# A change to a kernel

A Trainium2 kernel in Tile for eight cores. Each change is traced through the code before it is run; then its result is given, and at the end why.

## The inputs

From the reference program:

~~~python
kernel_name = 'mk_prb_d2_jaxref_r4_139f95'
~~~

The reference program's inputs, by name, type and shape, before any split over the cores:

~~~text
L0_attn_x: bfloat16 [4, 1024, 256]
L0_attn_W_qkv: bfloat16 [256, 768]
L0_attn_b_qkv: bfloat16 [768]
L0_attn_W_out: bfloat16 [256, 256]
L0_attn_b_out: bfloat16 [256]
L0_ffn_Wq: bfloat16 [256, 256]
L0_ffn_routers: bfloat16 [255, 256]
L0_ffn_leaf_keys: bfloat16 [256, 256]
L0_ffn_leaf_values: bfloat16 [256, 256]
L0_ffn_Wout_w: bfloat16 [256, 256]
L0_ffn_Wout_b: bfloat16 [256]
L1_attn_W_kqv: bfloat16 [256, 768]
L1_attn_b_kqv: bfloat16 [768]
L1_attn_W_o: bfloat16 [256, 256]
L1_attn_b_o: bfloat16 [256]
L1_ffn_router_w: bfloat16 [256, 8]
L1_ffn_gate_w: bfloat16 [8, 256, 256]
L1_ffn_up_w: bfloat16 [8, 256, 256]
L1_ffn_down_w: bfloat16 [8, 256, 256]
L1_ffn_shared_gate_w: bfloat16 [256, 512]
L1_ffn_shared_up_w: bfloat16 [256, 512]
L1_ffn_shared_down_w: bfloat16 [512, 256]
~~~

## The kernel

This version passes the check below.

~~~python
import ml_dtypes
import numpy as np
from concourse import mybir, bass
from concourse.libnrt import PhysicalAddress, get_dma_mask_from_physical, logical_to_physical_core_id
F32 = mybir.dt.float32
BF = mybir.dt.bfloat16
ACT = mybir.ActivationFunctionType
ALU = mybir.AluOpType
AX = mybir.AxisListType
POOL = mybir.EngineType.Pool
def input_shard_spec():
    return {"L0_attn_x": (("core_a", "core_b"), None, None)}
def _bf(a):
    return np.ascontiguousarray(a).astype(ml_dtypes.bfloat16)
def _phys(arm, rank):
    lg = arm.logical - arm.logical % 8 + rank
    return logical_to_physical_core_id(lg, arm.node_id_4, trn_type="TRN2")
def kernel(tc, ins, outs):
    nc = tc.nc
    out = outs[0]
    I = {k: v for k, v in ins.items()}
    par = nc.sync.partition_id() & 1
    kap = np.arange(128)
    mask_np = np.zeros((2, 128, 2, 128), np.float32)
    for p in range(2):
        for q in range(2):
            mask_np[p, :, q] = ((2 * kap + q)[:, None] <= (2 * kap + p)[None, :])
    sel_np = np.zeros((128, 4), np.float32)
    for r in range(4):
        sel_np[32 * r + 16, r] = 1.0
    pm_np = np.zeros((128, 2), np.float32)
    for m in range(2):
        pm_np[:, m] = ((kap // 16) % 2 == m)
    big = 2.0 ** 60
    ap_np = np.zeros((128, 16, 32), np.float32)
    bp_np = np.zeros((128, 16, 32), np.float32)
    ng_np = np.zeros((128, 4), np.float32)
    for t in range(128):
        ap_np[t, :, 16 + t % 8] = 1.0
        bp_np[t, :, 16:24] = -big
        bp_np[t, :, 16 + t % 8] = 0.0
    for r in range(4):
        for a in range(4):
            ng_np[32 * r + a, a] = -1.0
    s4_np = np.zeros((128, 32), np.float32)
    for p_ in range(128):
        s4_np[p_, 4 * (p_ // 16) + (p_ % 16) // 4] = 1.0
    m4_np = (kap[:, None] % 4 == np.arange(4)[None, :]).astype(np.float32)
    cons_np = np.concatenate([np.eye(128), s4_np, m4_np, ng_np, sel_np, pm_np, ap_np[:, 0, 16:32], bp_np[:, 0, 16:32]], 1)
    d_con = nc.inline_tensor(_bf(cons_np), "c_con")
    d_mask = nc.inline_tensor(_bf(mask_np), "c_mask")
    d_cT = nc.dram_tensor("cT_scratch", [2, 8, 256], BF, kind="Internal")
    from contextlib import ExitStack
    with ExitStack() as es:
        P = es.enter_context
        cp = P(tc.sbuf_pool(name="const", bufs=1))
        wk = P(tc.sbuf_pool(name="work", bufs=2))
        def ct(shape, dt, name):
            return cp.tile(shape, dt, name=name)
        con = ct([128, 206], BF, "con")
        nc.scalar.dma_start(out=con[:], in_=d_con[:, :])
        xt = ct([128, 4, 256], BF, "xt")
        gat = [ct([128, 4, 2, 2, 256], BF, f"gat{h}") for h in range(2)]
        for h in range(2):
            for b in range(4):
                (nc.vector if 4 * h + b >= 5 else nc.gpsimd).memset(gat[h][:, b], 0.0)
        xv = I["L0_attn_x"][:, :, :].rearrange("o (j i q) d -> q i (o j) d", q=2, i=128)
        for h in range(2):
            nc.sync.dma_start(out=xt[:, 2 * h:2 * h + 2], in_=xv[bass.ds(par, 1), :, 2 * h:2 * h + 2].rearrange("o i j d -> (o i) j d"))
        ident = con[:, 0:128]
        sel4 = con[:, 128:160]
        m4 = con[:, 160:164]
        negd = con[:, 164:168]
        sel = con[:, 168:172]
        pmb = con[:, 172:174]
        def load_w(name, cols, kb, eng):
            t = ct([128, kb, cols], BF, "w_" + name)
            eng.dma_start(out=t[:], in_=I[name][:, :].rearrange("(k p) c -> p k c", p=128))
            return t
        rout = ct([128, 2, 256], BF, "rout")
        nc.vector.memset(rout[:, 1, :], 0.0)
        nc.scalar.dma_start(out=rout[:, 0, :], in_=I["L0_ffn_routers"][0:128, :])
        nc.scalar.dma_start(out=rout[0:127, 1, :], in_=I["L0_ffn_routers"][128:255, :])
        Wq = load_w("L0_ffn_Wq", 256, 2, nc.scalar)
        Wqkv = load_w("L0_attn_W_qkv", 768, 2, nc.sync)
        bqkv = ct([1, 768], BF, "bqkv")
        nc.scalar.dma_start(out=bqkv[:], in_=I["L0_attn_b_qkv"][:].rearrange("(o n) -> o n", o=1))
        lval = load_w("L0_ffn_leaf_values", 256, 2, nc.sync)
        Wow = load_w("L0_ffn_Wout_w", 256, 2, nc.sync)
        WoutP = ct([128, 4, 256], BF, "WoutP")
        for c in range(2):
            nc.sync.dma_start(out=WoutP[64 * c:64 * c + 64], in_=I["L0_attn_W_out"][:, :].rearrange("(q p) c -> p q c", p=64))
        bo0 = ct([128, 256], BF, "bo0")
        nc.sync.dma_start(out=bo0[:], in_=I["L0_attn_b_out"][:].rearrange("(o n) -> o n", o=1).broadcast_to([128, 256]))
        bo1 = ct([128, 256], BF, "bo1")
        nc.sync.dma_start(out=bo1[:], in_=I["L0_ffn_Wout_b"][:].rearrange("(o n) -> o n", o=1).broadcast_to([128, 256]))
        Wkqv = load_w("L1_attn_W_kqv", 768, 2, nc.sync)
        bkqv = ct([128, 6], BF, "bkqv")
        nc.sync.dma_start(out=bkqv[:], in_=I["L1_attn_b_kqv"][:].rearrange("(m p) -> p m", p=128))
        bk, bv = bkqv[:, 0:2], bkqv[:, 4:6]
        mask = ct([128, 2, 128], BF, "mask")
        nc.sync.dma_start(out=mask[:], in_=d_mask[bass.ds(par, 1), :, :, :].rearrange("o p q c -> (o p) q c"))
        rw = load_w("L1_ffn_router_w", 8, 2, nc.sync)
        sgw = load_w("L1_ffn_shared_gate_w", 512, 2, nc.sync)
        suw = load_w("L1_ffn_shared_up_w", 512, 2, nc.sync)
        sdw = load_w("L1_ffn_shared_down_w", 256, 4, nc.sync)
        gw, uw, dw = [], [], []
        for e in range(8):
            for lst, nm in ((gw, "L1_ffn_gate_w"), (uw, "L1_ffn_up_w"), (dw, "L1_ffn_down_w")):
                t = ct([128, 2, 256], BF, f"{nm}_{e}")
                nc.sync.dma_start(out=t[:], in_=I[nm][e, :, :].rearrange("(k p) c -> p k c", p=128))
                lst.append(t)
        Wo = ct([128, 4, 256], BF, "Wo")
        wo_v = I["L1_attn_W_o"][:, :].rearrange("(m r v d) c -> r d m v c", m=2, r=4, v=2)
        bo = ct([1, 256], BF, "bo")
        nc.sync.dma_start(out=bo[:], in_=I["L1_attn_b_o"][:].rearrange("(o n) -> o n", o=1))
        WoN = load_w("L1_attn_W_o", 256, 2, nc.sync)
        halfneg = ct([128, 4], F32, "halfneg")
        nc.vector.memset(halfneg[:], -0.5)
        ones = ct([1, 128], BF, "ones")
        nc.vector.memset(ones[:], 1.0)
        zrow = ct([1, 512], BF, "zrow")
        nc.vector.memset(zrow[:], 0.0)
        An, Bn, Vn, mxp = [], [], [], []
        for i in range(2):
            for lst, nm, c0 in ((An, "An", 174), (Bn, "Bn", 190)):
                t = ct([128, 16, 32], BF, f"{nm}{i}")
                nc.vector.tensor_copy(t[:, :, 16:32], con[:, c0:c0 + 16].unsqueeze(1).broadcast_to([128, 16, 16]))
                lst.append(t)
            t = ct([128, 16, 32], BF, f"Vn{i}")
            nc.vector.memset(t[:], 0.0)
            nc.vector.memset(t[:, :, 16:17], 1.0)
            Vn.append(t)
            t = ct([128, 4, 32], BF, f"mx{i}")
            nc.vector.memset(t[:], 0.0)
            mxp.append(t)
        pm = ct([128, 2], F32, "pm")
        nc.vector.tensor_copy(pm[:], pmb)
        nc.vector.memset(Wo[:], 0.0)
        for r in range(4):
            for m in range(2):
                nc.sync.dma_start(out=Wo[32 * r:32 * r + 16, 2 * m:2 * m + 2, :], in_=wo_v[r, :, m])
        x1 = ct([128, 4, 256], F32, "x1")
        xnT = ct([128, 4, 2, 128], BF, "xnT")
        x1T = [ct([128, 2, 256], BF, f"x1T{h}") for h in range(2)]
        xall = [ct([128, 2, 2, 256], BF, f"xall{h}") for h in range(2)]
        KT = [ct([128, 2, 4, 128], BF, f"KT{h}") for h in range(2)]
        QE = [ct([128, 2, 2, 256], BF, f"QE{h}") for h in range(2)]
        V = [ct([128, 4, 16, 32], BF, f"V{h}") for h in range(2)]
        res = [ct([128, 2, 256], BF, f"res{h}") for h in range(2)]
        On = [ct([128, 4, 256], BF, f"Onh{h}") for h in range(2)]
        lall = ct([128, 2, 4, 8], F32, "lall")
        cc = P(tc.collective(replica_groups=[list(range(8))], sems=4,
                             shared_outs=[t[:] for t in xall] + [t[:] for t in gat]))
        def layernorm(src, dst, tiles, nm):
            n = len(tiles)
            st = wk.tile([128, n, 6], F32, name="st" + nm, tag="st")
            mv = wk.tile([128, n, 2], F32, name="mv" + nm, tag="mv")
            rs = wk.tile([128, n], F32, name="rs" + nm, tag="rs")
            ve = wk.tile([128, n], F32, name="ve" + nm, tag="ve")
            for a, j in enumerate(tiles):
                nc.vector.bn_stats(st[:, a, :], src[:, j, :])
                nc.vector.bn_aggr(mv[:, a, :], st[:, a, :])
            nc.vector.tensor_scalar(ve[:], mv[:, :, 1], 1e-5, None, ALU.add)
            nc.gpsimd.tensor_tensor(rs[:], ve[:], halfneg[:, 0:n], ALU.pow)
            for a, j in enumerate(tiles):
                nc.vector.tensor_scalar(dst[:, a, :], src[:, j, :], mv[:, a, 0:1], rs[:, a:a + 1],
                                        ALU.subtract, ALU.mult)
        psum = P(tc.psum_pool(name="psum", bufs=1))
        def s_unit():
            return psum.tile([128, 2, 512], F32, name="S", tag="S", bufs=2)
        def pt(shape, dt, name, tag):
            return psum.tile(shape, dt, name=name, tag=tag)
        alt = [0]
        def galt():
            alt[0] += 1
            return "GA" if alt[0] % 2 else "GB"
        def transposed(src, nm, tag):
            t = pt([128, 2, 256], BF, "tp" + nm, tag)
            for a in range(2):
                for b in range(2):
                    nc.tensor.transpose(t[:, b, a * 128:(a + 1) * 128], src[:, a, b * 128:(b + 1) * 128], ident)
            s = ct([128, 2, 256], BF, "T" + nm)
            nc.scalar.copy(s[:], t[:])
            return s
        def fold(lt, rhs, nm, tag):
            o = ct([128, 2, 256], BF, nm)
            gp = pt([128, 2, 256], F32, "f" + nm, tag)
            for a in range(2):
                for k in range(2):
                    nc.tensor.matmul(gp[:, a, :], lt[:, k, a * 128:(a + 1) * 128], rhs[:, k, :], start=(k == 0), stop=(k == 1))
            nc.scalar.copy(o[:], gp[:])
            return o
        wv = Wqkv[:].rearrange("p k (h c) -> p k h c", c=48)
        bv3 = bqkv[:].rearrange("o (h c) -> o h c", c=48)
        def l0_ln(H):
            xn = wk.tile([128, 2, 256], BF, name="xn", tag="xn")
            layernorm(xt, xn, [2 * H, 2 * H + 1], "a")
            return xn
        def l0_xt(H, a, xn, gt):
            j = 2 * H + a
            tp = pt([128, 2, 128], BF, "xtp", gt())
            for k in range(2):
                nc.tensor.transpose(tp[:, k, :], xn[:, a, k * 128:(k + 1) * 128], ident)
            nc.scalar.copy(xnT[:, j], tp[:])
        def l0_gate(H, a, gt, g):
            j = 2 * H + a
            zp = pt([128, 256], F32, "zp", gt())
            for k in range(2):
                nc.tensor.matmul(zp[:], xnT[:, j, k, :], FV["G"][:, k, :], start=(k == 0), stop=(k == 1))
            nc.scalar.activation(g[:, a], zp[:], ACT.Tanh, scale=0.5)
        def l0_qkv(H, a, gt):
            j = 2 * H + a
            XT = []
            for n3, dst in enumerate((An[a], Bn[a], Vn[a])):
                qp = pt([128, 16, 16], F32, "qp", gt())
                c0 = 16 * n3
                for k in range(2):
                    nc.tensor.matmul(qp[:], xnT[:, j, k, :], wv[:, k, :, c0:c0 + 16], start=(k == 0), stop=False)
                nc.tensor.matmul(qp[:], ones[:], bv3[:, :, c0:c0 + 16], start=False, stop=True)
                nc.scalar.copy(dst[:, :, 0:16], qp[:])
                T = wk.tile([128, 32, 16], BF, name=f"XT{n3}", tag=f"XT{n3}")
                nc.vector.transpose(T[:].rearrange("p t h -> p h t"), dst[:])
                XT.append(T[:].rearrange("p t h -> p (t h)"))
            return XT
        def l0_max(H, a, XT, gt):
            AT, BT, VT = XT
            mx = mxp[a]
            Vg = wk.tile([128, 4, 4, 32], BF, name="Vg", tag="Vg")
            for rp in range(2):
                S1 = s_unit()
                for tb in range(4):
                    for c in range(2):
                        cs = slice(128 * tb + 64 * c, 128 * tb + 64 * c + 64)
                        for q in range(2):
                            r = 2 * rp + q
                            nc.tensor.matmul(S1[64 * c:64 * c + 64, q, 64 * tb:64 * tb + 64], AT[32 * r:32 * r + 32, cs],
                                             BT[32 * r:32 * r + 32, cs], start=True, stop=True, tile_position=(32 * r, 64 * c))
                for tb in range(4):
                    for q in range(2):
                        r = 2 * rp + q
                        nc.tensor.matmul(S1[:, q, 256 + 32 * tb:288 + 32 * tb], VT[32 * r:32 * r + 32, 128 * tb:128 * tb + 128],
                                         ident[32 * r:32 * r + 32, 32 * r:32 * r + 32], start=True, stop=True, tile_position=(32 * r, 0))
                with nc.allow_low_precision("bf16 row max"):
                    nc.vector.tensor_reduce(mx[:, 2 * rp:2 * rp + 2, 0:4], S1[:, :, 0:256].rearrange("p r (b c) -> p r b c", c=64), AX.X, ALU.max)
                nc.scalar.copy(Vg[:, 2 * rp:2 * rp + 2], S1[:, :, 256:384].rearrange("p r (b c) -> p r b c", c=32))
            mtp = pt([128, 128], BF, "mtp", gt())
            nc.tensor.transpose(mtp[:], mx[:].rearrange("p r c -> p (r c)"), ident)
            mxT = wk.tile([128, 128], BF, name="mxT", tag="mxT")
            nc.vector.tensor_copy(mxT[:], mtp[:])
            return Vg, mxT
        def l0_exp(H, a, XT, mxT):
            AT, BT, VT = XT
            Pm = wk.tile([128, 4, 4, 128], BF, name="Pm", tag="Pm")
            for rp in range(2):
                S2 = s_unit()[:].rearrange("p r (b c) -> p r b c", c=128)
                for tb in range(4):
                    cs = slice(128 * tb, 128 * tb + 128)
                    for q in range(2):
                        r = 2 * rp + q
                        nc.tensor.matmul(S2[:, q, tb, :], BT[32 * r:32 * r + 32, cs], AT[32 * r:32 * r + 32, cs],
                                         start=True, stop=False, tile_position=(32 * r, 0))
                    for q in range(2):
                        r = 2 * rp + q
                        nc.tensor.matmul(S2[:, q, tb, :], negd[32 * r:32 * r + 32, tb:tb + 1].broadcast_to([32, 128]),
                                         mxT[32 * r:32 * r + 32, :], start=False, stop=True, tile_position=(32 * r, 0))
                nc.scalar.activation(Pm[:, 2 * rp:2 * rp + 2], S2, ACT.Exp, scale=0.25)
            return Pm
        def l0_tree(H, th):
            f = wk.tile([128, 2, 256, 2], F32, name="f", tag="f", bufs=1)
            nc.vector.tensor_scalar(f[:, :, :, 1], th[:], 0.5, 0.5, ALU.mult, ALU.add)
            nc.vector.tensor_scalar(f[:, :, :, 0], th[:], -0.5, 0.5, ALU.mult, ALU.add)
            def outer(nm, n, k, lo, hi, dt=F32):
                o = wk.tile([128, 2, n * k], dt, name=nm, tag=nm)
                nc.vector.tensor_tensor(o[:].rearrange("p a (n k) -> p a n k", k=k), lo.unsqueeze(3).broadcast_to([128, 2, n, k]), hi, ALU.mult)
                return o
            def lev(l):
                return f[:, :, (1 << l) - 1:(2 << l) - 1, :]
            def flat(l):
                return lev(l).rearrange("p a n b -> p a (n b)")
            P67 = outer("P67", 128, 2, flat(6), lev(7))
            P45 = outer("P45", 32, 2, flat(4), lev(5))
            P23 = outer("P23", 8, 2, flat(2), lev(3))
            P01 = outer("P01", 2, 2, flat(0), lev(1))
            P47 = outer("P47", 64, 4, P45[:], P67[:].rearrange("p a (n k) -> p a n k", k=4))
            P03 = outer("P03", 4, 4, P01[:], P23[:].rearrange("p a (n k) -> p a n k", k=4))
            return outer("lpb", 16, 16, P03[:], P47[:].rearrange("p a (n k) -> p a n k", k=16), BF)
        def l0_lpt(H, lpb, gt):
            lpT = wk.tile([128, 2, 2, 128], BF, name="lpT", tag="lpT")
            ltp = pt([128, 2, 2, 128], BF, "ltp", gt())
            for a in range(2):
                for k in range(2):
                    nc.tensor.transpose(ltp[:, a, k, :], lpb[:, a, k * 128:(k + 1) * 128], ident)
            nc.scalar.copy(lpT[:], ltp[:])
            return lpT
        def l0_back(H, a, Pm, Vg, lpT):
            j = 2 * H + a
            O0 = pt([128, 4, 4, 32], F32, "O0", "O")
            for r in range(4):
                for tb in range(4):
                    nc.tensor.matmul(O0[:, r, tb, 0:17], Pm[:, r, tb, :], Vg[:, r, tb, 0:17], start=True, stop=True)
            R0 = wk.tile([128, 16], F32, name="R0", tag="R0")
            nc.vector.reciprocal(R0[:].rearrange("p (r b) -> p r b", r=4), O0[:, :, :, 16])
            R4 = wk.tile([128, 16, 4], F32, name="R4", tag="R4")
            nc.vector.tensor_tensor(R4[:], R0[:].unsqueeze(2).broadcast_to([128, 16, 4]), m4.unsqueeze(1).broadcast_to([128, 16, 4]), ALU.mult)
            On4 = wk.tile([128, 16, 4, 16], BF, name="On4", tag="On4")
            for c in range(2):
                gs = slice(8 * c, 8 * c + 8)
                nc.vector.tensor_tensor(On4[:, gs], O0[:].rearrange("p r b d -> p (r b) d")[:, gs, 0:16].unsqueeze(2).broadcast_to([128, 8, 4, 16]),
                                        R4[:, gs].unsqueeze(3).broadcast_to([128, 8, 4, 16]), ALU.mult)
            CT = pt([128, 8, 32], F32, "CT", "O")
            for g8 in range(8):
                for c in range(2):
                    nc.tensor.matmul(CT[64 * c:64 * c + 64, g8, :], On4[:, 8 * c + g8].rearrange("p h d -> p (h d)"), sel4, start=True, stop=True,
                                     tile_position=(0, 64 * c))
            cT = wk.tile([128, 64, 4], BF, name="cT", tag="cT")
            nc.scalar.copy(cT[:].rearrange("p t h -> p (t h)"), CT[:].rearrange("p b c -> p (b c)"))
            apt = s_unit()
            aps = [apt[:, 0, 0:256], apt[:, 1, 0:256]]
            for k in range(2):
                for c in range(2):
                    nc.tensor.matmul(aps[c][64 * c:64 * c + 64, :], lpT[:, a, k, 64 * c:64 * c + 64], FV["Vp"][:, k, :], start=(k == 0), stop=False,
                                     tile_position=(0, 64 * c))
            for hq in range(4):
                for c in range(2):
                    nc.tensor.matmul(aps[c][64 * c:64 * c + 64, :], cT[64 * c:64 * c + 64, :, hq], WoutP[64 * c:64 * c + 64, hq, :],
                                     start=False, stop=(hq == 3), tile_position=(64 * c, 64 * c))
            for c in range(2):
                nc.vector.tensor_tensor(x1[64 * c:64 * c + 64, j, :], aps[c][64 * c:64 * c + 64, :], xb[64 * c:64 * c + 64, j, :], ALU.add)
        def l0_end(H, gt):
            xm = wk.tile([128, 2, 256], BF, name="xm", tag="xm")
            layernorm(x1, xm, [2 * H, 2 * H + 1], "b")
            for a in range(2):
                tp = pt([128, 2, 128], BF, "xtp2", gt())
                for k in range(2):
                    nc.tensor.transpose(tp[:, k, :], xm[:, a, k * 128:(k + 1) * 128], ident)
                nc.scalar.copy(x1T[H][:, :, a * 128:(a + 1) * 128], tp[:])
            for arm in tc.SwitchCoreId([POOL], n=512):
                r = arm.logical % 8
                me = int(arm) % 128
                nsem = 0
                for peer in (r, r ^ 1):
                    ph = _phys(arm, peer)
                    pa = PhysicalAddress.from_phys(ph)
                    mk = get_dma_mask_from_physical(me, ph)
                    cc.remote_dma(xall[H][:, r % 2], x1T[H][:], remote_sem=cc.sems[H], pid=pa.pnc,
                                  routing_id=pa.rid, dma_engine_mask=mk)
                    nsem += bin(get_dma_mask_from_physical(ph, me)).count("1")
                cc.wait_inc(cc.sems[H], nsem, acquire=[xall[H][:]])
        FV = {}
        def prep_gate():
            rT = transposed(rout, "rT", "GA")
            FV["G"] = fold(Wq, rT, "G", "O")
        def prep_leaf():
            lT = transposed(lval, "lT", "GA")
            wT = transposed(Wow, "wT", "O")
            FV["Vp"] = fold(lT, wT, "Vp", "GA")
        def layer0(H, xn, gt, first):
            l0_xt(H, 0, xn, gt)
            XT0 = l0_qkv(H, 0, gt)
            if first:
                prep_gate()
            l0_xt(H, 1, xn, gt)
            th = wk.tile([128, 2, 256], F32, name="th0", tag="th0")
            for a in range(2):
                l0_gate(H, a, gt, th)
            V0, m0 = l0_max(H, 0, XT0, gt)
            lpb = l0_tree(H, th)
            XT1 = l0_qkv(H, 1, gt)
            P0 = l0_exp(H, 0, XT0, m0)
            if first:
                prep_leaf()
            V1, m1 = l0_max(H, 1, XT1, gt)
            lpT = l0_lpt(H, lpb, gt)
            P1 = l0_exp(H, 1, XT1, m1)
            l0_back(H, 0, P0, V0, lpT)
            l0_back(H, 1, P1, V1, lpT)
            l0_end(H, gt)
        def l1_kv(H, gt):
            for i in range(4):
                l1_kv_piece(H, i, gt)
        def l1_kv_piece(H, i, gt):
            if i < 2:
                m = i
                kp = pt([128, 512], F32, "kp", gt())
                for k in range(2):
                    nc.tensor.matmul(kp[:], Wkqv[:, k, m * 128:(m + 1) * 128], xall[H][:, :, k, :], start=(k == 0), stop=(k == 1))
                nc.scalar.activation(KT[H][:, m].rearrange("p (c q) i -> p q c i", q=2), kp[:].rearrange("p (q c i) -> p q c i", q=2, c=2), ACT.Identity, bias=bk[:, m:m + 1])
            else:
                vp = pt([128, 2, 256], F32, "vp", gt())
                for c in range(2):
                    kb = 2 * (i - 2) + c
                    for k in range(2):
                        nc.tensor.matmul(vp[:, c], xall[H][:, c, k, 128 * (i - 2):128 * (i - 2) + 128], Wkqv[:, k, 512:768], start=(k == 0), stop=(k == 1))
                nc.scalar.copy(V[H][:, 2 * (i - 2):2 * (i - 2) + 2, :, 0:16], vp[:].rearrange("p c (h d) -> p c h d", d=16))
        bqf = ct([128, 2], F32, "bqf")
        def l1_q(H, gt):
            for m in range(2):
                qp = pt([128, 256], F32, "qp1", gt())
                for k in range(2):
                    nc.tensor.matmul(qp[:], Wkqv[:, k, 256 + m * 128:256 + (m + 1) * 128], x1T[H][:, k, :], start=(k == 0), stop=(k == 1))
                for v in range(2):
                    nc.vector.tensor_scalar(QE[H][:, m, v], qp[:], bqf[:, m:m + 1], pm[:, v:v + 1], ALU.add, ALU.mult)
        cbcs = [None, None]
        def l1_router(H, gt):
            l1_router_b(H, l1_router_a(H, gt), gt)
        def l1_router_a(H, gt):
            comb = wk.tile([128, 2, 8], BF, name="comb", tag="comb")
            for a in range(2):
                lp = pt([128, 8], F32, "lp", gt())
                for k in range(2):
                    nc.tensor.matmul(lp[:], x1T[H][:, k, a * 128:(a + 1) * 128], rw[:, k, :], start=(k == 0), stop=(k == 1))
                lg = wk.tile([128, 8], F32, name="lg", tag="lg")
                nc.vector.tensor_copy(lg[:], lp[:])
                t8 = wk.tile([128, 8], F32, name="t8", tag="t8")
                nc.vector.max(t8[:], lg[:])
                ng = wk.tile([128, 1], F32, name="ng", tag="ng")
                nc.vector.tensor_scalar(ng[:], t8[:, 0:1], -1.0, None, ALU.mult)
                ex = wk.tile([128, 8], F32, name="ex", tag="ex")
                sm = wk.tile([128, 1], F32, name="sm1", tag="sm1")
                nc.scalar.activation(ex[:], lg[:], ACT.Exp, bias=ng[:], accum_out=sm[:])
                nc.vector.reciprocal(sm[:], sm[:])
                nc.vector.scalar_tensor_tensor(ex[:], lg[:], t8[:, 1:2], ex[:], ALU.is_ge, ALU.mult)
                nc.vector.tensor_scalar(comb[:, a, :], ex[:], sm[:], None, ALU.mult)
            return comb
        def l1_router_b(H, comb, gt):
            ctp = pt([8, 256], BF, "ctp1", gt())
            for a in range(2):
                nc.tensor.transpose(ctp[:, a * 128:(a + 1) * 128], comb[:, a, :], ident)
            cTs = wk.tile([8, 256], BF, name="cTs", tag="cTs")
            nc.vector.tensor_copy(cTs[:], ctp[:])
            nc.sync.dma_start(out=d_cT[H], in_=cTs[:])
            cbc = wk.tile([128, 8, 256], BF, name="cbc", tag="cbc")
            nc.sync.dma_start(out=cbc[:], in_=d_cT[H].unsqueeze(0).broadcast_to([128, 8, 256]))
            cbcs[H] = cbc
        Ys = [None, None]
        blocks = [[(sgw, suw, None, sdw, f, f) for f in range(4)] +
                  [(gw[e], uw[e], e, dw[e], f, f) for e in range(8) for f in range(2)] for _ in range(2)]
        xs_c = {}
        def start_y(H):
            Ys[H] = pt([128, 2, 256], F32, "Y", "Y")
            nc.tensor.matmul(Ys[H][:], zrow[:, 0:128], zrow[:], start=True, stop=False)
        pend = []
        def moe_up(H, gt):
            gwt, uwt, e, dwt, fb, kd = blocks[H].pop(0)
            xu = x1T[H]
            if e is not None:
                if (H, e) not in xs_c:
                    xs = wk.tile([128, 2, 256], BF, name="xs", tag="xs", bufs=4)
                    nc.gpsimd.tensor_tensor(xs[:], x1T[H][:], cbcs[H][:, e, :].unsqueeze(1).broadcast_to([128, 2, 256]), ALU.mult)
                    xs_c[H, e] = xs
                xu = xs_c[H, e]
            gu = pt([128, 2, 256], F32, "gu", gt())
            for k in range(2):
                nc.tensor.matmul(gu[:, 0, :], gwt[:, k, fb * 128:(fb + 1) * 128], x1T[H][:, k, :], start=(k == 0), stop=(k == 1))
            for k in range(2):
                nc.tensor.matmul(gu[:, 1, :], uwt[:, k, fb * 128:(fb + 1) * 128], xu[:, k, :], start=(k == 0), stop=(k == 1))
            th = wk.tile([128, 256], BF, name="th", tag="th", bufs=4)
            nc.scalar.activation(th[:], gu[:, 0, :], ACT.Tanh, scale=0.5)
            sg = wk.tile([128, 256], BF, name="sg", tag="sg", bufs=4)
            nc.vector.scalar_tensor_tensor(sg[:], th[:], 1.0, gu[:, 0, :], ALU.add, ALU.mult)
            hh = wk.tile([128, 256], BF, name="hh", tag="hh", bufs=4)
            nc.vector.scalar_tensor_tensor(hh[:], gu[:, 1, :], 0.5, sg[:], ALU.mult, ALU.mult)
            pend.append((H, hh, dwt, kd))
        def moe_down():
            H, hh, dwt, kd = pend.pop(0)
            if Ys[H] is None:
                start_y(H)
            for a in range(2):
                nc.tensor.matmul(Ys[H][:, a, :], hh[:, a * 128:(a + 1) * 128], dwt[:, kd, :], start=False, stop=False)
        def units_of(H):
            prs = [(H, 0), (H, 2)] + ([(0, 0), (0, 2)] if H else [])
            return [(H, u, n, KH, kk, rp, 128 if (KH == H and kk) else 0, n == len(prs) - 1)
                    for u in range(4) for n, (KH, kk) in enumerate(prs) for rp in range(2)]
        def emit_s(st):
            H, u, n, KH, kk, rp, q0, last = st
            m, v = u // 2, u % 2
            S = s_unit()[:].rearrange("p r (c q) -> p r c q", c=2)
            for c in range(2):
                for q in range(2):
                    r = 2 * rp + q
                    nc.tensor.matmul(S[:, q, c, q0:256], KT[KH][32 * r:32 * r + 32, m, kk + c],
                                     QE[H][32 * r:32 * r + 32, m, v, q0:256], start=True, stop=True, tile_position=(32 * r, 0))
            Pt = wk.tile([128, 2, 512], BF, name="Pt", tag="Pt", bufs=5)
            Pa = Pt[:].rearrange("p r (c q) -> p r c q", c=2)
            nc.scalar.activation(Pa[:, :, :, q0:256], S[:, :, :, q0:256], ACT.Exp, scale=0.25, bias=shift[:])
            if KH == H:
                pv = Pa[:, :, :, q0:q0 + 128]
                nc.vector.tensor_tensor(pv, pv, mask[:].unsqueeze(1).broadcast_to([128, 2, 2, 128]), ALU.mult)
            return Pa
        Os = {}
        def emit_av(st, Pas):
            H, u, n, KH, kk, rp, q0, last = st
            m, v = u // 2, u % 2
            if n == 0:
                Os[H, u] = pt([128, 256], F32, "O", "O")
            O = Os[H, u]
            for c in range(2):
                qc = q0
                for r in range(4):
                    nc.tensor.matmul(O[32 * r:32 * r + 32, qc:256], V[KH][:, kk + c, 8 * m + 2 * r + v, :],
                                     Pas[r // 2][:, r % 2, c, qc:256], start=(n == 0 and c == 0), stop=(last and c == 1), tile_position=(0, 32 * r))
        def norm(H, u):
            OT = wk.tile([128, 8, 32], F32, name="OT", tag="OT")
            nc.vector.transpose(OT[:].rearrange("p b d -> p (b d)"), Os[H, u][:])
            nc.gpsimd.tensor_copy(lall[:, H, u], OT[:, :, 16])
            R = wk.tile([128, 8], F32, name="R", tag="R")
            nc.vector.reciprocal(R[:], OT[:, :, 16])
            Nb = wk.tile([128, 8, 32], BF, name="Nb", tag="Nb")
            nc.vector.tensor_tensor(Nb[:], OT[:], R[:].unsqueeze(2).broadcast_to([128, 8, 32]), ALU.mult)
            nc.vector.transpose(On[H][:, u], Nb[:].rearrange("p b d -> p (b d)"))
        def finish(H):
            Y = Ys[H]
            for u in range(4):
                for a in range(2):
                    nc.tensor.matmul(Y[:, a, :], On[H][:, u, a * 128:(a + 1) * 128], Wo[:, u, :], start=False, stop=False)
            nc.tensor.matmul(Y[:], zrow[:, 0:128], zrow[:], start=False, stop=True)
            for a in range(2):
                nc.vector.tensor_tensor(res[H][:, a, :], Y[:, a, :], x1b[:, 2 * H + a, :], ALU.add)
            for arm in tc.SwitchCoreId([POOL], n=512):
                r = arm.logical % 8
                me = int(arm) % 128
                ph = _phys(arm, 0)
                pa = PhysicalAddress.from_phys(ph)
                mk = get_dma_mask_from_physical(me, ph)
                for a in range(2):
                    cc.remote_dma(gat[H][:, r // 2, a, r % 2], res[H][:, a], remote_sem=cc.sems[2 + H], pid=pa.pnc,
                                  routing_id=pa.rid, dma_engine_mask=mk)
                if r == 0:
                    n = sum(2 * bin(get_dma_mask_from_physical(_phys(arm, q), me)).count("1") for q in range(8))
                    cc.wait_inc(cc.sems[2 + H], n, acquire=[gat[H][:]])
            ov = out[:, :, :].rearrange("b (j i p) d -> i b j (p d)", p=2, i=128)
            for a, eng in ((0, nc.sync), (1, nc.scalar if H else nc.sync)):
                eng.dma_start(out=ov[:, :, 2 * H + a, :], in_=gat[H][:, :, a].rearrange("i b p d -> i b (p d)"))
        shift = ct([128, 1], F32, "shift")
        nc.vector.memset(shift[:], -24.0)
        xn0 = l0_ln(0)
        xn1 = l0_ln(1)
        xb = ct([128, 4, 256], F32, "xb")
        bo01 = ct([128, 256], F32, "bo01")
        nc.gpsimd.tensor_tensor(bo01[:], bo0[:], bo1[:], ALU.add)
        for h in range(2):
            nc.gpsimd.tensor_tensor(xb[:, 2 * h:2 * h + 2], xt[:, 2 * h:2 * h + 2], bo01[:].unsqueeze(1).broadcast_to([128, 2, 256]), ALU.add)
        yg = [0]
        def gt0():
            yg[0] += 1
            return "GB" if yg[0] % 2 else "Y"
        layer0(0, xn0, gt0, True)
        tc.keep_in_program_order(nc.vector.tensor_copy(bqf[:], bkqv[:, 2:4]))
        b2 = ct([128, 256], F32, "b2")
        x1b = x1
        b2p = pt([128, 256], F32, "b2p", "GB")
        nc.tensor.matmul(b2p[:], ones[:], bo[:], start=True, stop=False)
        for m in range(2):
            nc.tensor.matmul(b2p[:], bv[:, m:m + 1].broadcast_to([128, 128]), WoN[:, m, :], start=False, stop=(m == 1))
        nc.scalar.copy(b2[:], b2p[:])
        nc.gpsimd.tensor_tensor(x1b[:, 0:2], x1[:, 0:2], b2[:].unsqueeze(1).broadcast_to([128, 2, 256]), ALU.add)
        for h in range(2):
            nc.gpsimd.memset(V[h][:], 0.0)
            nc.gpsimd.memset(V[h][:, :, :, 16:17], 1.0)
        layer0(1, xn1, lambda: "GA", False)
        with tc.manual_schedule(engines={mybir.EngineType.PE}):
            gb = lambda: "GB"
            kp = s_unit()
            for m in range(2):
                for k in range(2):
                    nc.tensor.matmul(kp[:, m], Wkqv[:, k, m * 128:(m + 1) * 128], xall[0][:, :, k, :], start=(k == 0), stop=(k == 1))
                nc.scalar.activation(KT[0][:, m].rearrange("p (c q) i -> p q c i", q=2), kp[:, m].rearrange("p (q c i) -> p q c i", q=2, c=2),
                                     ACT.Identity, bias=bk[:, m:m + 1])
            cmb = l1_router_a(0, gb)
            vp = s_unit()[:].rearrange("p b (c d) -> p (b c) d", c=2)
            for kb in range(4):
                for k in range(2):
                    nc.tensor.matmul(vp[:, kb], xall[0][:, kb % 2, k, 128 * (kb // 2):128 * (kb // 2) + 128], Wkqv[:, k, 512:768], start=(k == 0), stop=(k == 1))
            nc.scalar.copy(V[0][:, :, :, 0:16], vp.rearrange("p k (h d) -> p k h d", d=16))
            qp = s_unit()[:, :, 0:256]
            for m in range(2):
                for k in range(2):
                    nc.tensor.matmul(qp[:, m], Wkqv[:, k, 256 + m * 128:256 + (m + 1) * 128], x1T[0][:, k, :], start=(k == 0), stop=(k == 1))
                for v in range(2):
                    nc.vector.tensor_scalar(QE[0][:, m, v], qp[:, m], bqf[:, m:m + 1], pm[:, v:v + 1], ALU.add, ALU.mult)
            nc.gpsimd.tensor_tensor(x1b[:, 2:4], x1[:, 2:4], b2[:].unsqueeze(1).broadcast_to([128, 2, 256]), ALU.add)
            us = units_of(0) + units_of(1)
            nu = len(us)
            extra = {}
            extra[1] = [lambda: l1_router_b(0, cmb, gb)]
            for i in range(4):
                extra[4 + 2 * i] = [lambda i=i: l1_kv_piece(1, i, galt)]
            extra.setdefault(11, []).append(lambda: l1_q(1, galt))
            cm1 = []
            extra.setdefault(13, []).append(lambda: cm1.append(l1_router_a(1, galt)))
            extra.setdefault(16, []).append(lambda: l1_router_b(1, cm1[0], galt))
            Pts = {0: emit_s(us[0]), 1: emit_s(us[1])}
            nblk = 0.0
            cur = 0
            lastav = None
            for i in range(nu + 2):
                for f in extra.pop(i, []):
                    f()
                nblk += 40.0 / nu
                up = 0
                if nblk >= 1 - 1e-6:
                    nblk -= 1
                    if not blocks[cur] and cur == 0 and i >= 20:
                        while pend:
                            moe_down()
                        finish(0)
                        cur = 1
                    if blocks[cur]:
                        moe_up(cur, galt if i > 3 else gb)
                        up = 1
                if i + 2 < nu:
                    Pts[i + 2] = emit_s(us[i + 2])
                if i >= 2 and i % 2 == 0:
                    st = us[i - 1]
                    emit_av(st, [Pts.pop(i - 2), Pts.pop(i - 1)])
                    if st[7]:
                        norm(st[0], st[1])
                while len(pend) > (1 if up else 0):
                    moe_down()
            while blocks[1]:
                moe_up(1, galt)
                if len(pend) > 1:
                    moe_down()
            while pend:
                moe_down()
            for k in sorted(extra):
                for f in extra[k]:
                    f()
            finish(1)
~~~

## The check

Each version is built for the chip and then run in the instruction-level simulator with its race detector on. The run must end, and the outputs must be finite and agree with the reference within bounds. A version can fail by a data race, a semaphore race, a deadlock, NaN or inf, wrong values, a read of memory that it has not written, or a refusal by the build. The simulator fills memory that was never written with NaN and refuses most reads of bytes that still belong to an earlier tile. Tile gives a tile its slot at its first write; tiles of one tag take their slots in the order in which the code first writes them, while other ready work may be reordered; a deadlock over slots is found when the kernel is built.

## Change 1, to the kernel above

~~~diff
--- before.py
+++ after.py
@@ -32,6 +32,7 @@
     for m in range(2):
         pm_np[:, m] = ((kap // 16) % 2 == m)
     big = 2.0 ** 60
+    LO, HI = 1e-31, 1e31
     ap_np = np.zeros((128, 16, 32), np.float32)
     bp_np = np.zeros((128, 16, 32), np.float32)
     ng_np = np.zeros((128, 4), np.float32)
@@ -503,12 +504,59 @@
         def norm(H, u):
             OT = wk.tile([128, 8, 32], F32, name="OT", tag="OT")
             nc.vector.transpose(OT[:].rearrange("p b d -> p (b d)"), Os[H, u][:])
-            nc.gpsimd.tensor_copy(lall[:, H, u], OT[:, :, 16])
+            nc.vector.tensor_copy(lall[:, H, u], OT[:, :, 16])
             R = wk.tile([128, 8], F32, name="R", tag="R")
             nc.vector.reciprocal(R[:], OT[:, :, 16])
             Nb = wk.tile([128, 8, 32], BF, name="Nb", tag="Nb")
             nc.vector.tensor_tensor(Nb[:], OT[:], R[:].unsqueeze(2).broadcast_to([128, 8, 32]), ALU.mult)
             nc.vector.transpose(On[H][:, u], Nb[:].rearrange("p b d -> p (b d)"))
+        def exact(H):
+            nm = wk.tile([128, 2, 128], BF, name="nm", tag="sg", bufs=4)
+            nc.vector.tensor_scalar(nm[:], mask[:], big, -big, ALU.mult, ALU.add)
+            for u in range(4):
+                m, v = u // 2, u % 2
+                O = Os[H, u] = pt([128, 256], F32, "O", "O")
+                for a in range(2):
+                    keys = [(KH, kk) for KH in range(H + 1) for kk in range(4) if KH < H or kk < 2 * a + 2]
+                    n = len(keys)
+                    for r in range(4):
+                        S = s_unit()[:].rearrange("p r (c k) -> p (r c) k", k=128)
+                        for i, (KH, kk) in enumerate(keys):
+                            dg = KH == H and kk // 2 == a
+                            nc.tensor.matmul(S[:, i], QE[H][32 * r:32 * r + 32, m, v, a * 128:a * 128 + 128],
+                                             KT[KH][32 * r:32 * r + 32, m, kk], start=True, stop=not dg, tile_position=(32 * r, 0))
+                            if dg:
+                                nc.tensor.matmul(S[:, i], nm[:, kk % 2], ident, start=False, stop=True)
+                        mxr = wk.tile([128, 1], F32, name="mxr", tag="ng")
+                        nc.vector.tensor_reduce(mxr[:], S[:, 0:n], AX.XY, ALU.max)
+                        nc.vector.tensor_scalar(mxr[:], mxr[:], -0.25, None, ALU.mult)
+                        Pq = wk.tile([128, 8, 128], BF, name="Pq", tag="Pt", bufs=5)
+                        nc.scalar.activation(Pq[:, 0:n], S[:, 0:n], ACT.Exp, scale=0.25, bias=mxr[:])
+                        tp = pt([128, 8, 128], BF, "Ptp", "GA")
+                        for i in range(n):
+                            nc.tensor.transpose(tp[:, i], Pq[:, i], ident)
+                        Pk = wk.tile([128, 8, 128], BF, name="Pk", tag="Pt", bufs=5)
+                        nc.vector.tensor_copy(Pk[:, 0:n], tp[:, 0:n])
+                        for i, (KH, kk) in enumerate(keys):
+                            nc.tensor.matmul(O[32 * r:32 * r + 32, a * 128:a * 128 + 128], V[KH][:, kk, 8 * m + 2 * r + v, :],
+                                             Pk[:, i], start=(i == 0), stop=(i == n - 1), tile_position=(0, 32 * r))
+                norm(H, u)
+        def guard(H, gt):
+            lv = lall[:, H].rearrange("p u b -> p (u b)")
+            ok = wk.tile([128, 32], F32, name="ok", tag="ok")
+            nc.vector.tensor_scalar(ok[:], lv, LO, None, ALU.is_ge)
+            nc.vector.scalar_tensor_tensor(ok[:], lv, HI, ok[:], ALU.is_le, ALU.mult)
+            cnt = wk.tile([128, 1], BF, name="cnt", tag="cnt")
+            with nc.allow_low_precision("counts up to 32"):
+                nc.vector.tensor_reduce(cnt[:], ok[:], AX.X, ALU.add)
+            cp_ = pt([1, 1], F32, "cp", gt())
+            nc.tensor.matmul(cp_[:], cnt[:], onec[:], start=True, stop=True)
+            ci = wk.tile([1, 1], mybir.dt.int32, name="ci", tag="ci")
+            nc.vector.tensor_copy(ci[:], cp_[:])
+            E = mybir.EngineType
+            c = nc.values_load(ci[0:1, 0:1], engines=[E.PE, E.Activation, E.DVE, E.Pool], min_val=0, max_val=4096)
+            with tc.If(c < 4096, preferred_fallthrough_block=False):
+                exact(H)
         def finish(H):
             Y = Ys[H]
             for u in range(4):
@@ -533,6 +581,8 @@
             for a, eng in ((0, nc.sync), (1, nc.scalar if H else nc.sync)):
                 eng.dma_start(out=ov[:, :, 2 * H + a, :], in_=gat[H][:, :, a].rearrange("i b p d -> i b (p d)"))
         shift = ct([128, 1], F32, "shift")
+        onec = ct([128, 1], BF, "onec")
+        nc.vector.memset(onec[:], 1.0)
         nc.vector.memset(shift[:], -24.0)
         xn0 = l0_ln(0)
         xn1 = l0_ln(1)
@@ -604,6 +654,7 @@
                     if not blocks[cur] and cur == 0 and i >= 20:
                         while pend:
                             moe_down()
+                        guard(0, galt)
                         finish(0)
                         cur = 1
                     if blocks[cur]:
@@ -627,4 +678,5 @@
             for k in sorted(extra):
                 for f in extra[k]:
                     f()
+            guard(1, galt)
             finish(1)
~~~

### Trace

1. Hunks in the diff's order.
 - `LO, HI = 1e-31, 1e31`: two Python floats.
 - `norm`: the copy into `lall[:, H, u]` moves from gpsimd to vector.
 - `exact(H)`: new. It uses tags `sg` (nm), `O`, `S`, `ng` (mxr), `Pt` (Pq, Pk) and `GA` (Ptp), then calls `norm`.
 - `guard(H, gt)`: new. It uses tags `ok`, `cnt`, `ci`, one [1,1] PSUM tile in GA or GB, a register load on four engines, and a `tc.If` around `exact`.
 - `onec`: a [128,1] bf16 constant set to 1.
 - Calls: `guard(0, galt)` before `finish(0)`, and `guard(1, galt)` before `finish(1)`.

2. `norm`. `OT` and `lall` are both SBUF tiles. The copy runs between the DVE transpose that writes `OT` and the DVE reciprocal that reads it. The Trainium skill's Vector engine page warns that same-engine read-after-write needs a wait. Tile tracks these accesses and emits it, as for the reciprocal that reads `OT` already. No raw semaphore belongs to the removed Pool copy. Closed.

3. Position of `guard(0)`. `units_of(0)` has 2·4·2 = 16 units and `units_of(1)` has 4·4·2 = 32, so nu = 48 and `nblk` grows by 0.8333 a trip. Trip 0 gives 0.833 and no block. Trips 1 to 5 each pop one (1.667, 1.5, 1.333, 1.167, 1.0), and trip 6 pops none. Five pops per six trips empty the 20 entries of `blocks[0]` at i = 23. Trip 24 has 0.833, and trip 25 has 1.667 with the list empty, so `guard(0)` runs at i = 25.

4. Is `lall[:, 0]` complete there? `norm(0, u)` runs at i = 4, 8, 12, 16, when `us[i-1]` has `last`. All four u are written. For H = 1, `norm(1, u)` runs at 24, 32, 40, 48, and the loop ends at 49, before `guard(1)`. Every element of [128, 4, 8] is written first, by `OT[:, :, 16]`, which is [128, 8]. Closed, no unwritten read.

5. Is an `O` accumulation open when `exact(0)` claims the single `O` slot? At i = 24 units 22 and 23 are consumed; unit 23 is the last of (1, 0), so `norm(1, 0)` follows. The next `O` tile starts at i = 26 with unit 24. At i = 25 the slot has no later reader. Inside, each `O` is read by `norm` before the next u. Closed.

6. Tag `Pt`, five slots. At i = 24 `emit_s(us[26])` runs, and 22 and 23 are consumed. Units 24, 25 and 26 stay live across the If, leaving two slots. Does `exact` need a third? `Pq` is read by the transposes, then `Pk` is written and read by the AV matmuls. The next `Pq` needs the earlier `Pq` released, whose readers are already past. Slots come from a pool of free ones, so two suffice; a strict ring would instead reach unit 24's slot, but the allocator is described as free-slot based. Size is 8·128·2 = 2048 bytes, equal to 2·512·2. At `guard(1)` none is live.

7. Other tags. `nm` is 2·128 bf16 = 512 bytes, the size of `sg`; each `sg` tile is read inside its own `moe_up`, so no `sg` reader is owed. `mxr` matches `ng`. `Ptp` is 8·128·2 = 2048 bytes, one bank. `S` is four banks with two buffers, plus GA, GB, O, Y: eight banks, unchanged. `Ys[0]` is still open at `guard(0)`, but lies in its own bank, and nothing in `exact` or `guard` writes it.

8. New SBUF: ok 2·128, cnt 2·32, ci 2·32, onec 32 bytes, about 0.4 KiB. Constants come to about 120 KiB and work tiles to about 81 KiB, roughly 201 KiB against about 208 KiB usable. The gap is well beyond the growth.

9. `guard` values. `ok = (lv >= 1e-31)`, then `(lv <= 1e31) * ok`: 0 or 1. The reduce over 32 gives at most 32, exact in bf16, and it stands inside `allow_low_precision`. The matmul has lhsT `cnt` [128,1] and rhs `onec` [128,1], giving [1,1]: 128·32 = 4096, exact in fp32. The copy to int32 is PSUM to SBUF on DVE, which is legal. `onec` is memset before any guard call, and the closure finds it since the call comes later.

10. Is the branch taken? Sums are of exp(0.25·s − 24), with exp(−24) near 4e-11. A sum below 1e-31 needs every scaled score under about −47, and one above 1e31 needs a score near 95. The passing outputs with ordinary drawn inputs make neither likely. With c = 4096, `c < 4096` is false and `exact` is skipped; `On` keeps the earlier result.

11. Would `exact` compile and be right if taken? `S[:, i]` has queries in partitions and keys in columns, from lhsT [32,128] and rhs [32,128]. n is at most 4 + 4 = 8, filling two banks. `nm` is 0 or −2^60; its matmul against `ident` gives `nm[key, kk % 2, query]`, the mask of `emit_s`, where kk is even and c is the parity. For a = 0, keys 0 and 1 are diagonal; for a = 1, keys 2 and 3, matching `q0`. For H = 1, a = 0, n = 6.

12. Accumulation there. Each `start=True` clears bits over its bank, so an open neighbour would be lost; but each `S[:, i]` group closes, with the `nm` matmul where the key is diagonal, before the next starts. Two row tiles in one bank: all strips of one S tile use the same 32r, and the full-height `nm` matmul alternates with them. The Trainium skill's PSUM page states the collision for different row tiles of one tiling mode, and matmuls complete in program order; overlap between tiling modes is not stated. The alternation with the `nm` matmul lies only in the skipped branch.

13. Rest of `exact`. The bf16 transposes write whole 128-element runs, even and aligned. In `O`, `start=(i == 0)` at a = 1 clears bits of quadrant r after the a = 0 group is complete; the data stay. The activation has bias `mxr` [128,1], and the DVE reduce has one PSUM input. Operands are legal.

14. Control flow. Instructions inside the If run on PE, ACT and DVE, and the register is loaded on these and Pool. SP takes no part, and no DMA or remote write lies inside. The If is one unit inside `manual_schedule` for PE; how the builder combines the two is not printed, nor is `values_load`. PE order is cp matmul, register read, If, finish: each waits only for earlier work. No cycle appears.

15. GA/GB parity. `galt` advances once per guard; the [1,1] tile takes a one-slot tag, its sole reader is the `ci` copy, and later gu tiles follow in order. Closed.

16. Weighing. No fault was met. The riskiest new access is the `Pt` slots in `exact(0)` with three units live; the closing fact is that `Pq` and `Pk` need only the two free slots. Values are unchanged because the count is 4096. The remaining risk is the builder's treatment of an If under manual scheduling. The forecast is a pass.

Verdict before the run: it passes the check (chance of passing: 70 in 100).

### Result

The version deadlocked.

~~~text
concourse.bass_interp.DeadlockException: Deadlock detected!
Tile xs_7149 (needed by I-7150, InstTensorTensor from kernel.py::451) is waiting for a slot of tag 'xs' (without tag= or offset=, a tile's tag is its name) of pool 'work' (bufs=4); all of that tag's slots are held by xs_6913, xs_6972, xs_7032, xs_7100.
Tile Pq_5046 (needed by I-5034, BassTileConditionalBlock from kernel.py::558) is waiting for a slot of tag 'Pt' of pool 'work' (bufs=5); only 3 of that tag's slots are held (by Pt_4952, Pt_4981, Pt_4991), but this control-flow block can't start until as many are free as its body uses.
If the tiles on a line above must be live at the same time, raise bufs= for their tag or give some of them another tag.
Core 0, ins I-5713, InstMatmult from kernel.py::564 deadlocked waiting for instruction I-5205, InstStreamTranspose from kernel.py::512 to complete in instruction I-5713
Core 0, ins I-5713, InstMatmult from kernel.py::564 deadlocked waiting for instruction I-5034, BassTileConditionalBlock from kernel.py::558 to start in instruction I-5713
Core 0, ins I-5714, InstMatmult from kernel.py::564 deadlocked waiting for instruction I-5205, InstStreamTranspose from kernel.py::512 to complete in instruction I-5714
Core 0, ins I-5714, InstMatmult from kernel.py::564 deadlocked waiting for instruction I-5713, InstMatmult from kernel.py::564 to start in instruction I-5714
Core 0, ins I-5715, InstMatmult from kernel.py::564 deadlocked waiting for instruction I-5713, InstMatmult from kernel.py::564 to start in instruction I-5715
Core 0, ins I-5716, InstMatmult from kernel.py::564 deadlocked waiting 
~~~

## Trying a fix

The message says that the conditional block, whose body contains `Pq_5046`, cannot start: only three of the five `Pt` slots are held, by `Pt_4952`, `Pt_4981` and `Pt_4991`, so two are free and the body uses more. At i = 25 those three are units 24, 25 and 26. Units 24 and 25 are read by `emit_av` at i = 26, and unit 26 later still, all behind the block in PE order, so they cannot be freed first. The lines that allocate `Pq` and `Pk` in `Pt` with `bufs=5` set it off; the body makes 64 such tiles and likely reserves all five. The `xs` line likely follows from stopped matmuls; the message is cut. A repair needs slots that no live unit holds. Tag `Pm` has two, dead after layer 0, of 4096 bytes each against 2048.

~~~diff
--- before.py
+++ after.py
@@ -531,10 +531,10 @@
                         nc.vector.tensor_reduce(mxr[:], S[:, 0:n], AX.XY, ALU.max)
                         nc.vector.tensor_scalar(mxr[:], mxr[:], -0.25, None, ALU.mult)
-                        Pq = wk.tile([128, 8, 128], BF, name="Pq", tag="Pt", bufs=5)
+                        Pq = wk.tile([128, 8, 128], BF, name="Pq", tag="Pm")
                         nc.scalar.activation(Pq[:, 0:n], S[:, 0:n], ACT.Exp, scale=0.25, bias=mxr[:])
                         tp = pt([128, 8, 128], BF, "Ptp", "GA")
                         for i in range(n):
                             nc.tensor.transpose(tp[:, i], Pq[:, i], ident)
-                        Pk = wk.tile([128, 8, 128], BF, name="Pk", tag="Pt", bufs=5)
+                        Pk = wk.tile([128, 8, 128], BF, name="Pk", tag="Pm")
                         nc.vector.tensor_copy(Pk[:, 0:n], tp[:, 0:n])
                         for i, (KH, kk) in enumerate(keys):
~~~

The block no longer asks for `Pt`, and both `Pm` slots are free once layer 0 is done. Two slots suffice: each `Pq` ends with its transposes and each `Pk` with its AV matmuls. SBUF does not grow. The tags `S`, `O`, `GA`, `sg`, `ng`, `OT`, `R` and `Nb` have no tile at i = 25 whose reader lies behind the block. What remains is a fault that the deadlock hid, in the build of the branch or its register load; a pass is likelier. Chance of passing: 77 in 100.

The patched version passed the check.

The pass bears out that the block lacked free `Pt` slots: with only the tags of `Pq` and `Pk` changed, it can start. It does not show that the body reserves all five slots, which stays a guess, and the exact repair in `exact` is likely not executed with these inputs; the patched version was not run on a chip. The patch cures the fault. A tag of their own, at 4 KiB, is another place to mend.

## Why change 1 failed

The deciding rule is in the message: a control-flow block starts only when as many slots are free as its whole body uses. Before the change no such block stood in the PE order. Each `Pt` tile took its slot alone, and the `emit_av` matmuls that free the older ones came soon after, with nothing between that waited for a whole set of slots.

On a chip. The build stops while the instructions are being ordered, so no program exists and nothing reaches a chip.

The trace in hindsight. Step 6 went wrong. It counted correctly that units 24, 25 and 26 are live and that two slots remain, then closed on "Slots come from a pool of free ones, so two suffice". That treated the body as if each tile were allocated on its own, with slots recycled inside the block. An `If` is scheduled as a discrete unit, which should have raised the question of what the whole body needs before it starts.

Step 14's "each waits only for earlier work. No cycle appears" is false as well: the block waits for `Pt` releases by `emit_av` calls that the code issues after `guard(0, galt)`. Following the three live tiles to their last readers, at i = 26 and i = 28, and setting those beside `tc.manual_schedule(engines={mybir.EngineType.PE})`, shows the risk before the run.

Step 16 named this as the riskiest access but closed it on step 6. The trip counts in steps 3 and 4 recount correctly.

To carry over. When a `tc.If` body borrows a pool tag, list the tiles of that tag live at the block and check that enough slots for the whole body are free before it starts. A live tile whose last reader is fixed behind the block on a manually scheduled engine can close a cycle.
